# A change to a kernel

A Trainium2 kernel in raw Bass. Each change is traced through the code before it is run; then its result is given, and at the end why.

## The inputs

From the reference program:

~~~python
kernel_name = 'mk_perceiver_d2_seqx_r8_9d4441'
~~~

The reference program's inputs, by name, type and shape:

~~~text
x: float32 [128, 32, 128]
ctx_1024: float32 [128, 257, 128]
L0_xattn_Wk: float32 [128, 128]
L0_xattn_Wv: float32 [128, 128]
L0_xattn_bv: float32 [128]
L0_xattn_Wq: float32 [128, 128]
L0_xattn_bq: float32 [128]
L0_xattn_Wo: float32 [128, 128]
L0_xattn_bo: float32 [128]
L0_attn_Wq: float32 [128, 128]
L0_attn_bq: float32 [128]
L0_attn_Wk: float32 [128, 128]
L0_attn_bk: float32 [128]
L0_attn_Wv: float32 [128, 128]
L0_attn_bv: float32 [128]
L0_attn_Wpos: float32 [128, 128]
L0_attn_Wf: float32 [128, 128]
L0_attn_bf: float32 [128]
L0_attn_u: float32 [16, 8]
L0_attn_v: float32 [16, 8]
L0_attn_gamma: float32 [128]
L0_attn_beta: float32 [128]
L0_ffn_Wg: float32 [128, 8]
L0_ffn_alpha: float32 [8]
L0_ffn_ln_w: float32 [8, 128]
L0_ffn_ln_b: float32 [8, 128]
L0_ffn_fc1_w: float32 [8, 128, 512]
L0_ffn_fc1_b: float32 [8, 512]
L0_ffn_fc2_w: float32 [8, 512, 128]
L0_ffn_fc2_b: float32 [8, 128]
L1_xattn_Wq: float32 [128, 128]
L1_xattn_Wk: float32 [128, 128]
L1_xattn_Wv: float32 [128, 128]
L1_xattn_Wo: float32 [128, 128]
L1_xattn_bo: float32 [128]
L1_attn_w_q: float32 [128, 128]
L1_attn_w_k: float32 [128, 32]
L1_attn_w_v: float32 [128, 32]
L1_attn_w_o: float32 [128, 128]
L1_attn_norm_w: float32 [128]
L1_ffn_router_w: float32 [8, 128]
L1_ffn_w1: float32 [8, 128, 512]
L1_ffn_w2: float32 [8, 512, 128]
~~~

## The kernel

This version passes the check below. Parts that the changes do not touch are left out, as marked.

~~~python
from contextlib import ExitStack
import numpy as np
import concourse.bass as bass
from concourse import mybir
from concourse.alu_op_type import AluOpType as ALU
F32 = mybir.dt.float32
I32 = mybir.dt.int32
U32 = mybir.dt.uint32
ACT = mybir.ActivationFunctionType
AX = mybir.AxisListType
DS = bass.ds
P = 128
D = 128
SEQS, LEN = 128, 32
CTX = 257
B4 = P // LEN
TILES = SEQS // B4
HALF = TILES // 2
H, HD = 16, 8
G, H4 = 4, 4
KC = 86
CHUNKS = ((0, 86), (86, 86), (172, 85))
E, F, FC = 8, 512, 4
TOPK = 2
TOKENS = SEQS * LEN
REGION = TOKENS + P
SPARE = E * REGION
WIDTH = D + 1
# ... lines 29 to 33 left out
AROUND = 8
C_ID, C_M16, C_M4G, C_M4P, C_R4 = 0, 128, 144, 148, 152
C_CAUSAL, C_ROPE, C_PE, C_IOTA = 184, 216, 248, 280
C_TRI, C_ONES = 288, 416
C_JOB, C_BASE = 544, 544 + JOBS
C_DEST, C_PAD = C_BASE + E, C_BASE + E + TOPK * TILES
# ... lines 40 to 46 stand in the diff
    c[:, C_ID:C_ID + P] = np.eye(P)
    c[p, C_M16 + p // HD] = 1.0
    c[p, C_M4G + (p // HD) % H4] = 1.0
    c[p, C_M4P + p // LEN] = 1.0
    c[p, C_R4 + p % LEN] = 1.0
    i, j = p[:, None] % LEN, np.arange(LEN)[None, :]
    c[:, C_CAUSAL:C_CAUSAL + LEN] = np.where(j <= i, 0.0, MASKED)
    d = np.arange(HD)
    theta = np.power(np.float32(10000.0), (-2.0 * (d // 2) / HD).astype(np.float32)).astype(np.float32)
    ang = np.arange(LEN, dtype=np.float32)[:, None] * theta[None, :]
# ... lines 57 to 62 stand in the diff
    pe[:, 0::2], pe[:, 1::2] = np.sin(pa), np.cos(pa)
    c[:, C_PE:C_PE + LEN] = pe.T
    c[:, C_IOTA:C_IOTA + E] = np.arange(E)
    c[:, C_TRI:C_TRI + P] = (p[:, None] < p[None, :])
    c[:, C_ONES:C_ONES + P] = 1.0
    c[:, C_JOB:C_JOB + JOBS] = np.arange(JOBS) * P
    c[:, C_BASE:C_BASE + E] = np.arange(E) * REGION
    c[:, C_DEST:C_DEST + TOPK * TILES] = TOPK * p[:, None] + [TOPK * P * t + k for t in range(TILES) for k in range(TOPK)]
    c[:, C_PAD:C_PAD + PADS] = TOPK * TOKENS + P * np.arange(PADS) + p[:, None]
    c[:, C_SECOND:C_SECOND + P] = (p % 32 == 1)[:, None]
# ... lines 73 to 77 left out
class Tile:
    def __init__(self, step, p, stage, halves=HALF, unroll=2):
        self.half, self.par, self.unroll = step + (p - stage) // unroll, (p - stage) % unroll, unroll
        self.two = self.par % 2
        self.known = isinstance(step, int)
        self.live = not self.known or 0 <= self.half < halves
# ... lines 84 to 86 left out
    def cols(self, width=P):
        return DS(self.n * width, width) if not self.known else slice(self.n * width, (self.n + 1) * width)
    def nth(self, each=1):
        return (self.n + 1) * each
    def nth_of_pair(self, each=1):
        return (self.half + 1) * each
    def past(self, back=1):
        return not self.known or self.n >= back
# ... lines 95 to 98 left out
    def before(self, back=1, each=1):
        return (self.n + 1 - back) * each
def over_tiles(eng, stages, work, halves=HALF, unroll=2):
# ... lines 102 to 118 left out
        self.x_new = m.sem(name + "_x_new")
# ... lines 120 to 124 left out
    def dve(self, dve, t):
        m, nc = self.m, self.m.nc
        dve.wait_ge(self.x_new, t.nth())
        nc.vector.memset(m.gate[:, 0:1], 0.0)
        nc.vector.bn_stats(self.bnst[:, t.par, :], m.X[:, t.cols()]).then_inc(self.stats_done, 1)
        dve.wait_ge(self.stats_done, t.nth())
        if t.past(2):
            dve.wait_ge(self.pool_step, t.before(2, self.steps))
        nc.vector.memset(m.gate[:, 1:2], 0.0)
        nc.vector.bn_aggr(self.mv[:, t.par, :], self.bnst[:, t.par, :]).then_inc(self.mv_ready, 1)
# ... lines 135 to 176 left out
def normed(m, out, t, factor):
    return m.nc.vector.tensor_scalar(out, m.X[:, t.cols()], m.MEAN[:, t.cols(1)], factor[:, t.cols(1)],
                                     ALU.subtract, ALU.mult)
# ... lines 180 to 183 left out
def setup_pass(m):
# ... lines 185 to 188 left out
    evac = m.sem("fold_evacuated")
    zeroed = m.sem("setup_zeroed")
    last_done, last_stored = m.sem("setup_last_values"), m.sem("setup_last_stored")
    tail = Tail(m, "setup", [sinks(m, "z")])
# ... lines 193 to 196 left out
    with nc.Block() as block:
# ... lines 198 to 208 left out
        def _(pe):
            pe.wait_ge(loaded, 16 * len(loads))
            mm = nc.tensor.matmul
# ... lines 212 to 214 left out
            mm(m.ps[1][:, 0:D], ws["Wv0"][:, :], ws["Wo0T"][:, :], **one).then_inc(folded, 1)
            bias = [("bv0", "Wo0T", 0), ("bv_a", "Wf", 1), (None, None, 2)]
            for n, (vec, wt, row) in enumerate(bias):
                dst = m.ps[2 + n][:, 0:D]
                if vec:
                    k = m.colidx[vec]
                    mm(dst, m.cols[:, k:k + 1].broadcast_to([D, P]), ws[wt][:, :], start=True, stop=False)
                mm(dst, ones_row, m.rows[0:1, row * D:(row + 1) * D], start=not vec, stop=True).then_inc(folded, 1)
            mm(m.ps[5][:, 0:LEN], ws["Wpos"][:, :], c[:, C_PE:C_PE + LEN], **one).then_inc(folded, 1)
            mm(m.ps[6][:, 0:D], ws["ctx_last"][:, :], ws["WvT_x"][:, :], **one).then_inc(folded, 1)
        @block.vector
        def _(dve):
            nc.vector.memset(m.ptab[:, :, :], 0.0).then_inc(zeroed, 1)
            tail.dve_all(dve, x_in)
            dve.wait_ge(folded, 6)
            nc.vector.tensor_copy(m.last_values[:, :], m.ps[6][:, 0:D]).then_inc(last_done, 1)
            dve.wait_ge(zeroed, 1)
            s0 = float(D) ** -0.5
            nc.vector.tensor_scalar(m.M0[:, :], m.ps[0][:, 0:D], 1.0, None, ALU.mult).then_inc(evac, 1)
            nc.vector.tensor_scalar(m.c0[:, :], m.ps[0][:, D:D + 1], s0, None, ALU.mult).then_inc(evac, 1)
            nc.vector.tensor_copy(m.N0[:, :], m.ps[1][:, 0:D]).then_inc(evac, 1)
# ... lines 236 to 244 stand in the diff
        @block.gpsimd
        def _(pool):
            pool.wait_ge(loaded, 16 * len(loads))
            tail.pool_all(pool)
def cross_one_head(m):
# ... lines 250 to 252 left out
    s = {n: m.sem("p1_" + n) for n in (
        "zT_ps", "zT", "q_ps", "q", "scores", "maxed", "probs", "pT_ps", "pT", "o_ps", "o", "oT_ps", "oT", "y_ps",
        "recip", "xb", "z", "z2", "z2T_ps", "z2T", "q2_ps", "q2")}
    gamma, beta = m.colidx["gamma"], m.colidx["beta"]
    tail = Tail(m, "p1", [sinks(m, "ln")])
    ident = m.const[:, C_ID:C_ID + P]
    ps = m.ps
    s0 = float(D) ** -0.5
    with ExitStack() as own, nc.Block() as block:
        sb = lambda n, shape: own.enter_context(nc.sbuf_tensor("p1_" + n, shape, F32))
        ctxT = sb("ctxT", [P, 2, B4, CTX])
        ctxN = sb("ctxN", [KC, 2, B4, 3, D])
        z, o, zT, qT, oT = sb("z", [P, 2, D]), sb("o", [P, 2, D]), sb("zT", [P, 2, P]), sb("qT", [P, 2, P]), sb("oT", [P, 2, P])
        prob = sb("prob", [P, 2, CTX])
        pT = sb("pT", [KC, 2, 3, P])
        xb = sb("xb", [P, 2, D])
        z2, z2T = sb("z2", [P, 2, D]), sb("z2T", [P, 2, P])
        nmax, total, recip = sb("nmax", [P, 2]), sb("total", [P, 4]), sb("recip", [P, 2])
        STAGES = 9
        def bank_read(pe, a, b, read_a, read_b):
            if a.known and not a.live:
                pe.wait_ge(s[read_a], TILES)
# ... lines 275 to 279 left out
        def _(sp):
            def work(at):
                t = at(0)
                if t.live:
                    if t.past(2):
                        sp.wait_ge(s["scores"], t.before(2))
                    sp.dma_start(ctxT[:, t.par], m.ctxT_dram[:, t.cols(B4 * CTX)].rearrange(
                        "d (b k) -> d b k", k=CTX)).then_inc(ctx_in[t.par], 16)
                t = at(2)
                if t.live:
                    if t.past(2):
                        sp.wait_ge(s["o_ps"], t.before(2))
                    sp.dma_start(ctxN[:, t.par], m.ctxN_dram[DS(t.n, 1)].rearrange(
                        "a p (b c d) -> p (a b) c d", b=B4, c=3)).then_inc(rows_in[t.par], 16)
            over_tiles(sp, 2, work)
        @block.tensor
        def _(pe):
            def work(at):
                t = at(2)
                if t.live:
# ... lines 300 to 303 left out
                    for b in range(B4):
                        last = nc.tensor.matmul(ps[3 + t.par][b * LEN:(b + 1) * LEN, 0:CTX],
# ... lines 306 to 309 left out
                if t.live:
# ... lines 311 to 313 left out
                    for c, (k0, rows) in enumerate(CHUNKS):
                        last = nc.tensor.transpose(ps[5][:rows, c * P:(c + 1) * P], prob[:, t.par, k0:k0 + rows], ident)
# ... lines 316 to 321 left out
                    nc.tensor.matmul(ps[7][:, 0:D], oT[:, t.par, :], m.N0[:, :], start=True, stop=True).then_inc(s["y_ps"], 1)
# ... lines 323 to 327 left out
                    nc.tensor.matmul(ps[2][:, 0:P], m.M0[:, :], zT[:, t.par, :], start=True, stop=True).then_inc(s["q_ps"], 1)
# ... lines 329 to 337 left out
                    nc.tensor.transpose(ps[1][:, 0:P], o[:, t.par, :], ident).then_inc(s["oT_ps"], 1)
# ... lines 339 to 343 left out
                    nc.tensor.transpose(ps[0][:, 0:P], z[:, t.par, :], ident).then_inc(s["zT_ps"], 1)
# ... lines 345 to 362 left out
        def _(act):
            def work(at):
# ... lines 365 to 393 left out
                if t2.live:
                    if t2.past(2):
                        act.wait_ge(s["q2_ps"], t2.before(2))
                    nc.scalar.activation(z2T[:, t2.par, :], ps[0][:, P:2 * P], ACT.Identity,
                                         scale=m.cols[:, gamma:gamma + 1],
                                         bias=m.cols[:, beta:beta + 1]).then_inc(s["z2T"], 1)
# ... lines 400 to 415 left out
        def _(dve):
            def work(at):
# ... lines 418 to 435 left out
                    nc.vector.tensor_copy(pT[:KC, t.par, 0:2, :], ps[5][:KC, 0:2 * P]).then_inc(s["pT"], 1)
# ... lines 437 to 447 left out
                if t.live:
                    dve.wait_ge(tail.pool_step, t.nth(tail.steps))
                    if t.past(2):
                        dve.wait_ge(s["z2T_ps"], t.before(2))
                    normed(m, z2[:, t.par, :], t, m.RN).then_inc(s["z2"], 1)
            over_tiles(dve, STAGES, work)
        @block.gpsimd
        def _(pool):
            def work(at):
                t = at(4)
                if t.live:
                    if t.past(2):
                        pool.wait_ge(tail.x_new, t.before(2))
                    nc.gpsimd.tensor_tensor(xb[:, t.par, :], m.X[:, t.cols()], m.b0[:, :], ALU.add).then_inc(s["xb"], 1)
                t = at(6)
                if t.live:
                    tail.pool(pool, t)
            over_tiles(pool, STAGES, work)
def relative_scores(m):
    nc, ps = m.nc, m.ps
    done, moved, stored = m.sem("p3_done"), m.sem("p3_moved"), [m.sem(f"p3_stored{n}") for n in range(4)]
    moved_a = m.sem("p3_moved_a")
    with ExitStack() as own, nc.Block() as block:
        rows = own.enter_context(nc.sbuf_tensor("p3_rows", [P, 4, H * LEN], F32))
        @block.tensor
        def _(pe):
            for i in range(LEN):
# ... lines 475 to 477 left out
                last = nc.tensor.matmul(bank[:, :, 0:i + 1], m.QV[:, i::LEN], m.ptab[:, :, LEN - i:LEN + 1],
                                        start=True, stop=(i == LEN - 1))
                if i < LEN - 1:
                    last = nc.tensor.matmul(bank[:, :, i + 1:LEN], m.QV[:, i + 1::LEN], m.ptab[:, :, 0:LEN - 1 - i],
                                            start=False, stop=True)
                last.then_inc(done, 1)
        @block.vector
        def _(dve):
            for i in range(0, LEN, 2):
                dve.wait_ge(done, i + 1)
                if i >= 4:
                    dve.wait_ge(stored[i % 4], 16 * (i // 4))
                nc.vector.tensor_copy(rows[:, i % 4, :], ps[i % 8][:, :]).then_inc(moved, 1)
        @block.scalar
        def _(act):
            for i in range(1, LEN, 2):
                act.wait_ge(done, i + 1)
                if i >= 4:
                    act.wait_ge(stored[i % 4], 16 * (i // 4))
                nc.scalar.activation(rows[:, i % 4, :], ps[i % 8][:, :], ACT.Copy).then_inc(moved_a, 1)
        @block.sync
# ... lines 499 to 512 stand in the diff
    ident = c[:, C_ID:C_ID + P]
# ... lines 514 to 531 stand in the diff
            wk, wv = m.w["Wk_a"][:, :], m.w["Wv_a"][:, :]
        else:
            wk, wv = m.w["w_k"][:, :], m.w["w_v"][:, :]
# ... lines 535 to 550 stand in the diff
                sp.dma_start(m.bias[:, :].rearrange("p (e f) -> p e f", e=E)[:, :, 0:D],
                             m.a["b2"].rearrange("p (e d) -> p e d", e=E)).then_inc(s["experts_in"], 16)
                over_tiles(sp, 2, work)
# ... lines 554 to 571 stand in the diff
                    pe.wait_ge(s["zT"], t.nth())
# ... lines 573 to 601 stand in the diff
                    pe.wait_ge(s["v"], t.nth(H4))
                    if t.past():
# ... lines 604 to 633 stand in the diff
        def _(act):
            def work(at):
# ... lines 636 to 663 stand in the diff
                    act.wait_ge(s["ones"], 3)
                    if t.past(2):
                        act.wait_ge(s["o_ps"], t.before(2))
# ... lines 667 to 680 stand in the diff
                    else:
                        nc.scalar.activation(zT4[:, t.par], four, ACT.Copy,
                                             scale=col("norm_w")).then_inc(s["zT"], 1)
                t = at(3)
# ... lines 685 to 693 stand in the diff
                        w = m.w1[:, e * F:(e + 1) * F]
                        nc.scalar.activation(w, w, ACT.Copy, scale=m.ln_w[:, e:e + 1]).then_inc(s["scaled"], 1)
# ... lines 696 to 738 stand in the diff
                    if t.past(2):
# ... lines 740 to 749 stand in the diff
                        dve.wait_ge(s["shifted"], t.before(2))
                    nc.vector.tensor_reduce(mx[:, t.par, :], by_head(score[:, t.par, :]), AX.X,
# ... lines 752 to 792 stand in the diff
                    sc = by_head(score[:, t.par, :])
                    nc.gpsimd.tensor_tensor(sc, sc, mx[:, t.par, :].unsqueeze(2).broadcast_to([P, H, LEN]),
                                            ALU.subtract).then_inc(s["shifted"], 1)
                t = at(6)
                if t.live:
                    tail.pool(pool, t)
                t = at(4)
                if t.live:
                    if t.past(2):
                        pool.wait_ge(tail.x_new, t.before(2))
                    if relative:
                        more = m.bA[:, :]
                    else:
                        pool.wait_ge(s["zres"], t.nth())
                        more = zres[:, t.par, :]
                    nc.gpsimd.tensor_tensor(xb[:, t.par, :], m.X[:, t.cols()], more, ALU.add).then_inc(s["xb"], 1)
# ... lines 809 to 813 left out
def cross_many_heads(m):
    nc, ps, c = m.nc, m.ps, m.const
# ... lines 816 to 823 left out
    tail = Tail(m, "p6", [sinks(m, "z"), sinks(m, "rms")])
    ident = c[:, C_ID:C_ID + P]
    ones, second = c[:, C_ONES:C_ONES + P], c[:, C_SECOND:C_SECOND + P]
    s0 = float(D) ** -0.5
    quad = m.quad[:, :].rearrange("p (g n) -> p g n", g=G)
    with ExitStack() as own, nc.Block() as block:
        sb = lambda n, shape: own.enter_context(nc.sbuf_tensor("p6_" + n, shape, F32))
        ctxT = sb("ctxT", [P, 2, B4, CTX])
        z, zT, oT, xb = (sb(n, [P, 2, P]) for n in ("z", "zT", "oT", "xb"))
        q_all = sb("q_all", [P, 2, B4, H4, LEN])
        kT, v, vl = sb("kT", [P, B4, CTX]), sb("v", [P, B4, 2, P]), sb("vl", [P, 2, B4, LEN])
        nm, nmT, p_last = sb("nm", [P, 2, P]), sb("nmT", [P, 2, P]), sb("p_last", [P, B4, P])
        pT = sb("pT", [P, 2, G, 2 * P])
        masked = sb("masked", [P, 2, H4, LEN])
        halves, recip = sb("halves", [P, 2, LEN]), sb("recip", [P, LEN])
# ... lines 839 to 845 left out
        def past(t, b, back):
            return t.past_unit(b, back, B4)
        @block.sync
        def _(sp):
            def work(at):
                t = at(0)
                if t.live:
                    if t.past(2):
                        sp.wait_ge(joined.x_new, t.before(2))
                    sp.dma_start(y[:, t.par, :], results[t.cols(), :]).then_inc(y_in[t.par], 16)
                t = at(2)
                if t.live:
                    if t.past(2):
                        sp.wait_ge(s["v_ps"], t.before(2, B4))
                    sp.dma_start(ctxT[:, t.par], m.ctxT_dram[:, t.cols(B4 * CTX)].rearrange(
                        "d (b k) -> d b k", k=CTX)).then_inc(ctx_in[t.par], 16)
                    if t.past(2):
                        sp.wait_ge(s["sums_ps"], t.before(2, B4))
                    sp.dma_start(vl[0:P:LEN, t.par], last_values[:, DS(t.n, 1)].rearrange(
                        "g a b e -> g (a b) e")).then_inc(vl_in[t.par], 16)
# ... lines 866 to 870 left out
        def _(pe):
            mm = nc.tensor.matmul
            def scores(t, b):
# ... lines 874 to 877 left out
                for g in range(G):
                    rows = slice(32 * g, 32 * g + 32)
                    last = mm(quad[:, g, 0:CTX], q_all[rows, t.par, b], kT[rows, b, :],
                              start=True, stop=True, tile_position=(32 * g, 0))
                last.then_inc(s["scores"], 1)
            def scores_turned(t, b, following):
# ... lines 884 to 888 left out
                for n in range(2):
                    for g in range(G):
                        rows = slice(32 * g, 32 * g + 32)
# ... lines 892 to 970 left out
                        nc.tensor.transpose(ps[7][:, P:2 * P], z[:, nxt.par, :], ident).then_inc(s["zT_ps"], 1)
# ... lines 972 to 1046 left out
                nc.vector.tensor_copy(nm[:, b % 2, 0:P:32], quad[:, :, LAST]).then_inc(s["last"], 1)
# ... lines 1048 to 1115 left out
                        nc.gpsimd.tensor_tensor(xb[:, prev.par, :], m.X[:, prev.cols()], m.bX[:, :], ALU.add).then_inc(s["xb"], 1)
# ... lines 1117 to 1134 left out
def route(m, name, layer):
    nc, ps, c = m.nc, m.ps, m.const
# ... lines 1137 to 1139 left out
    SETS = 4
    scattered = [m.sem(name + f"_scattered{n}") for n in range(SETS)]
    ident = c[:, C_ID:C_ID + P]
    tri, ones = c[:, C_TRI:C_TRI + P], c[:, C_ONES:C_ONES + P]
# ... lines 1144 to 1148 left out
        sb = lambda n, shape, dt=F32: own.enter_context(nc.sbuf_tensor(name + "_" + n, shape, dt))
        z, zT, x = sb("z", [P, 2, P]), sb("zT", [P, 2, P]), sb("x", [P, SETS, TOPK, WIDTH])
# ... lines 1151 to 1154 left out
        cum, both = sb("cum", [P, 2, E]), sb("both", [P, 2, E])
# ... lines 1156 to 1162 left out
        full, before = sb("full", [P, E, TILES]), sb("before", [P, E, E])
# ... lines 1164 to 1189 left out
                    nc.tensor.transpose(ps[t.two][:, 0:P], z[:, t.two, :], ident).then_inc(s["zT_ps"], 1)
# ... lines 1191 to 1214 left out
            def work(at):
                t = at(2)
                if t.live:
                    act.wait_ge(s["logit_ps"], t.nth())
                    if t.past(2):
                        act.wait_ge(s["which"], t.before(2))
                    nc.scalar.activation(logits[:, t.two, :], ps[4 + t.two][:, 0:E], ACT.Copy).then_inc(s["logits"], 1)
                t = at(1)
                if t.live:
                    act.wait_ge(s["zT_ps"], t.nth())
                    if t.past(2):
                        act.wait_ge(s["logit_ps"], t.before(2))
                    nc.scalar.activation(zT[:, t.two, :], ps[t.two][:, 0:P], ACT.Copy).then_inc(s["zT"], 1)
                t = at(5)
                if t.live:
                    act.wait_ge(s["slotf"], t.nth())
                    if t.past(SETS):
                        act.wait_ge(scattered[t.par], t.half * 16 * TOPK)
                    nc.scalar.activation(slot[:, t.par, :], slotf[:, t.two, :], ACT.Copy).then_inc(s["slot"], 1)
                    where = c[:, C_DEST:C_DEST + TOPK * TILES][:, t.cols(TOPK)]
                    nc.scalar.activation(x[:, t.par, :, D], where, ACT.Copy).then_inc(s["dest"], 1)
# ... lines 1236 to 1299 left out
                    nc.vector.tensor_tensor(both[:, t.two, :], h[:, 0:E], h[:, E:2 * E], ALU.add).then_inc(s["both"], 1)
# ... lines 1301 to 1360 left out
            def work(at):
                t = at(6)
                if t.live:
                    pool.wait_ge(s["slot"], t.nth())
                    pool.wait_ge(s["x"], t.nth())
                    pool.wait_ge(s["dest"], t.nth())
                    if t.past():
                        pool.wait_ge(s["go"], t.before())
                    nc.gpsimd.tensor_tensor(tiny[:, :], c[:, 0:1], c[:, 0:1], ALU.mult).then_inc(s["go"], 1)
                    for k in range(TOPK):
                        nc.gpsimd.indirect_dma_start(
                            m.xs_dram[:, :], bass.IndirectOffsetOnAxis(ap=slot[:, t.par, k:k + 1], axis=0),
                            x[:, t.par, k, :], None).then_inc(scattered[t.par], 16)
# ... lines 1374 to 1376 left out
def experts(m, name, layer):
    nc, ps = m.nc, m.ps
    s = {n: m.sem(name + "_" + n) for n in ("xT_ps", "xT", "w", "h_ps", "h", "aT", "y_ps", "y", "dest", "go")}
    SETS = 8
# ... lines 1381 to 1385 left out
    ident = m.const[:, C_ID:C_ID + P]
    biased = layer == 0
    with ExitStack() as own, nc.Block() as block:
        sb = lambda n, shape: own.enter_context(nc.sbuf_tensor(name + "_" + n, shape, F32))
# ... lines 1390 to 1402 left out
            def work(at):
                t = at(0)
                if t.live:
                    if t.past(SETS):
                        sp.wait_ge(s["xT_ps"], t.before(SETS))
                        sp.wait_ge(s["dest"], t.before(SETS))
                    row = sp.value_load(m.job_row[0:1, t.cols(1)], min_val=0, max_val=SPARE + (E - 1) * P)
                    sp.dma_start(x[:, t.par, :], m.xs_dram[DS(row, P), :]).then_inc(x_in[t.par], 16)
# ... lines 1411 to 1413 left out
            def work(at):
                t = at(6)
                if t.live:
                    pool.wait_ge(s["y"], t.nth())
                    pool.wait_ge(s["dest"], t.nth())
                    if t.past():
                        pool.wait_ge(s["go"], t.before())
                    nc.gpsimd.tensor_tensor(tiny[:, :], m.const[:, 0:1], m.const[:, 0:1], ALU.mult).then_inc(s["go"], 1)
                    nc.gpsimd.indirect_dma_start(
                        m.ys_dram[:, :], bass.IndirectOffsetOnAxis(ap=dest[:, t.par:t.par + 1], axis=0),
                        y[:, t.par, :], None).then_inc(scattered[t.par], 16)
# ... lines 1425 to 1462 left out
            def work(at):
                t = at(3)
                if t.live:
                    act.wait_ge(s["h" if biased else "h_ps"], t.nth())
                    if t.past(2):
                        act.wait_ge(s["y_ps"], t.before(2))
                    nc.scalar.activation(aT[:, t.two, :], h[:, t.two, :] if biased else ps[2 + t.two][:, :],
                                         gelu).then_inc(s["aT"], 1)
                t = at(1)
                if t.live:
                    act.wait_ge(s["xT_ps"], t.nth())
                    if t.past(2):
                        act.wait_ge(s["h_ps"], t.before(2))
                    nc.scalar.activation(xT[:, t.two, :], ps[t.two][:, 0:P], ACT.Copy).then_inc(s["xT"], 1)
                    act.wait_ge(x_in[t.par], t.nth_of_pair(16))
                    if t.past(SETS):
                        act.wait_ge(scattered[t.par], t.half * 16)
                    nc.scalar.activation(dest[:, t.par:t.par + 1], x[:, t.par, D:D + 1], ACT.Copy).then_inc(s["dest"], 1)
# ... lines 1481 to 1515 left out
def combine(m, name):
# ... lines 1517 to 1520 left out
    x_new, stored = m.sem(name + "_x_new"), m.sem(name + "_stored")
    with ExitStack() as own, nc.Block() as block:
# ... lines 1523 to 1539 left out
        def _(dve):
            for n in range(TILES // GROUP):
                dve.wait_ge(y_in[n], 16)
                tiles = range(n * GROUP, (n + 1) * GROUP)
                for k, sem in ((0, added), (1, x_new)):
                    for t in tiles:
# ... lines 1546 to 1549 left out
                        nc.vector.scalar_tensor_tensor(x, y[:, t, k * D:(k + 1) * D], gates[:, g:g + 1], x, ALU.mult,
                                                       ALU.add).then_inc(sem, 1)
# ... lines 1552 to 1561 left out
def build(nc, a, out, upto=99):
    m = Chip()
    m.nc = nc
    with ExitStack() as ctx:
# ... lines 1566 to 1574 left out
        sb = lambda name, shape, dt=F32: ctx.enter_context(nc.sbuf_tensor("sb_" + name, shape, dt))
        m.quad = ctx.enter_context(nc.psum_tensor("quad", [P, 4 * 512], F32))
        m.ps = [m.quad[:, n * 512:(n + 1) * 512] for n in range(4)]
        m.ps += [ctx.enter_context(nc.psum_tensor(f"bank{n}", [P, 512], F32)) for n in range(4, 8)]
        m.X = sb("X", [P, TILES * D])
        m.MEAN, m.RZ, m.RN = sb("MEAN", [P, TILES]), sb("RZ", [P, TILES]), sb("RN", [P, TILES])
        m.const = sb("const", [P, C_ALL])
        m.bnst, m.mv, m.rstd = sb("bnst", [P, 2, 6]), sb("mv", [P, 2, 2]), sb("rstd", [P, 4])
        m.mv_all, m.factor = sb("mv_all", [P, 2 * TILES]), sb("factor", [P, TILES])
# ... lines 1584 to 1586 left out
        m.ptab = sb("ptab", [P, H, 1 + LEN])
        m.QV = sb("QV", [P, TILES * P])
        m.gates = sb("gates", [P, TILES, TOPK])
        m.b1, m.ln_w, m.ln_b = sb("b1", [P, E * FC]), sb("ln_w", [P, E]), sb("ln_b", [P, E])
        m.job_row, m.job_expert = sb("job_row", [P, JOBS], I32), sb("job_expert", [P, AROUND + JOBS + AROUND], I32)
        m.w1, m.w2 = sb("w1", [P, E * F]), sb("w2", [P, E * F])
        m.bias = sb("bias", [P, E * F])
        m.a = a
        m.bqu = sb("bqu", [P, 2])
        m.cols, m.rows = sb("cols", [P, len(COLS)]), sb("rows", [1, 3 * D])
        m.colidx = {n: k for k, n in enumerate(COLS)}
        m.c_bq0 = m.colidx["bq0"]
        m.w = {n: sb("w_" + n, [P, w]) for n, w in WEIGHTS.items()}
        m.setup_loads = [(m.const[:, :], a["const"]), (m.cols[:, :], a["cols"]), (m.rows[:, :], a["rows"])]
# ... lines 1601 to 1607 stand in the diff
        m.last_values = sb("last_values", [SEQS, D])
        m.out_dram = out.rearrange("(t b) i d -> t (b i) d", b=B4)
        passes = [setup_pass, cross_one_head, relative_scores, relative_attention,
                  experts_one, cross_many_heads, causal_attention, experts_two]
        for f in passes[:upto]:
            f(m)
            m.end_pass()
COLS = ("bq0", "bv0", "bv_a", "bq_a", "bk_a", "u", "v", "gamma", "beta", "norm_w")
# ... lines 1616 to 1618 left out
def lay_out(i):
# ... lines 1620 to 1622 left out
    padded = np.concatenate([ctx, np.zeros((SEQS, 1, D), np.float32)], 1)
# ... lines 1624 to 1653 left out
~~~

## The check

Each version is built for the chip and then run in the instruction-level simulator with its race detector on. The run must end, and the outputs must be finite and agree with the reference within bounds. A version can fail by a data race, a semaphore race, a deadlock, NaN or inf, wrong values, a read of memory that it has not written, or a refusal by the build. The simulator fills memory that was never written with NaN and refuses most reads of bytes that still belong to an earlier tile.

## Change 1, to the kernel above

~~~diff
--- before.py
+++ after.py
@@ -40,7 +40,8 @@
 C_POW = C_PAD + PADS
 C_Z, C_LN, C_RMS = C_POW + 1, C_POW + 3, C_POW + 5
 C_SECOND = C_POW + 7
-C_ALL = C_SECOND + P
+C_QROPE = C_SECOND + P
+C_ALL = C_QROPE + P
 def shape_constants():
     c = np.zeros((P, C_ALL), np.float32)
     p = np.arange(P)
@@ -57,6 +58,7 @@
     sign = np.where(np.arange(LEN) % 2 == 0, -1.0, 1.0)[:, None]
     rope = (np.cos(ang) + np.sin(ang) * sign).astype(np.float32)
     c[:, C_ROPE:C_ROPE + LEN] = rope.T[p % HD]
+    c[:, C_QROPE:C_QROPE + P] = (c[:, C_M4G:C_M4G + H4, None] * rope.T[p % HD][:, None, :]).reshape(P, P)
     inv = (1.0 / 10000.0 ** (np.arange(0.0, D, 2.0) / D)).astype(np.float32)
     pa = np.arange(LEN, dtype=np.float32)[:, None] * inv[None, :]
     pe = np.zeros((LEN, D), np.float32)
@@ -236,9 +238,10 @@
             for n, dst in enumerate((m.b0, m.bA, m.bX)):
                 nc.vector.tensor_copy(dst[:, :], m.ps[2 + n][:, 0:D]).then_inc(evac, 1)
             nc.vector.tensor_tensor(
-                m.ptab[:, :, 1:1 + LEN],
-                m.ps[5][:, 0:LEN].unsqueeze(1).broadcast_to([P, H, LEN]),
-                c[:, C_M16:C_M16 + H].unsqueeze(2).broadcast_to([P, H, LEN]), ALU.mult).then_inc(evac, 1)
+                m.ptab[:, :, 1:1 + LEN].rearrange("p (h g) j -> p h g j", g=G),
+                m.ps[5][:, 0:LEN].unsqueeze(1).unsqueeze(1).broadcast_to([P, H4, G, LEN]),
+                c[:, C_M16:C_M16 + H].rearrange("p (g h) -> p h g", g=G).unsqueeze(3).broadcast_to(
+                    [P, H4, G, LEN]), ALU.mult).then_inc(evac, 1)
             for k, (a, b) in enumerate(((m.colidx["bq_a"], m.colidx["u"]), (m.colidx["bq_a"], m.colidx["v"]))):
                 nc.vector.tensor_tensor(m.bqu[:, k:k + 1], m.cols[:, a:a + 1], m.cols[:, b:b + 1],
                                         ALU.add).then_inc(evac, 1)
@@ -499,14 +502,15 @@
         def _(sp):
             for i in range(LEN):
                 sp.wait_ge(moved_a if i % 2 else moved, i // 2 + 1)
-                sp.dma_start(m.bd_dram[:, i, :], rows[:, i % 4, :]).then_inc(stored[i % 4], 16)
+                sp.dma_start(m.bd_dram[:, :, i, :], rows[:, i % 4, :].rearrange(
+                    "p (h n) -> p h n", h=H4)).then_inc(stored[i % 4], 16)
             for n in range(4):
                 sp.wait_ge(stored[n], 16 * (LEN // 4))
 def self_attention(m, name, relative):
     nc, ps, c = m.nc, m.ps, m.const
     s = {n: m.sem(name + "_" + n) for n in (
-        "z", "zT_ps", "zT", "qk_ps", "v_ps", "q", "k", "v", "k_dve", "k_pool", "scores", "summed", "maxed",
-        "shifted", "probs", "pT_ps", "pT", "o_ps", "recip", "o", "oT_ps", "oT", "y_ps", "xb", "zres", "ones",
+        "z", "zT_ps", "zT", "qk_ps", "v_ps", "q_sum", "q", "k", "v", "scores", "summed", "maxed",
+        "shifted", "probs", "pT", "o_ps", "recip", "o", "oT_ps", "oT", "y_ps", "xb", "zres", "ones",
         "experts_in", "b1_ps", "scaled")}
     bd_in = [m.sem(name + "_bd_in_a"), m.sem(name + "_bd_in_b")]
     tail = Tail(m, name, [sinks(m, "z")] + ([sinks(m, "ln")] if relative else []))
@@ -514,18 +518,20 @@
     col = lambda n: m.cols[:, m.colidx[n]:m.colidx[n] + 1]
     scale = float(D if relative else HD) ** -0.5
     STAGES = 5
-    BY_DVE = 3 if relative else 2
-    BY_POOL = B4 - BY_DVE
+    quad = m.quad[:, :].rearrange("p (g n) -> p g n", g=G)
+    zT_ps, oT_ps = ps[4][:, 0:P], ps[4][:, P:2 * P]
+    q_ps, k_ps, q2_ps = ps[5][:, 0:P], ps[5][:, P:2 * P], ps[5][:, 2 * P:3 * P]
+    v_ps, o_ps = ps[6], ps[7]
+    y_ps = quad[:, 0, P:2 * P]
     with ExitStack() as own, nc.Block() as block:
         sb = lambda n, shape: own.enter_context(nc.sbuf_tensor(name + "_" + n, shape, F32))
-        z, qT, kT = (sb(n, [P, 2, P]) for n in ("z", "qT", "kT"))
+        z, kT = (sb(n, [P, 2, P]) for n in ("z", "kT"))
+        q_all = sb("q_all", [P, 2, B4, H4, LEN])
         zT4 = sb("zT4", [P, 2, B4, H4, LEN])
-        k_all = sb("k_all", [P, 2, B4, H, LEN])
         v_all = sb("v_all", [P, 2, B4 * G, H4, HD + 1])
         bd = sb("bd", [P, 2, H * LEN])
-        score, prob = sb("score", [P, 2, H * LEN]), sb("prob", [P, 2, H * LEN])
+        score, prob, pT = (sb(n, [P, 2, H * LEN]) for n in ("score", "prob", "pT"))
         mx, recip = sb("mx", [P, 2, H]), sb("recip", [P, 2, H])
-        pT = sb("pT", [P, 2, G, P])
         o, oT, xb, zres = (sb(n, [P, 2, P]) for n in ("o", "oT", "xb", "zres"))
         wq = m.w["Wq_a" if relative else "w_q"][:, :]
         if relative:
@@ -535,16 +541,18 @@
         wo = m.w["Wf" if relative else "w_o"][:, :]
         rope = c[:, C_ROPE:C_ROPE + LEN].unsqueeze(1).broadcast_to([P, B4, LEN])
         by_seq = lambda ap: ap.rearrange("p (b i) -> p b i", i=LEN)
-        by_head = lambda ap: ap.rearrange("p (h j) -> p h j", j=LEN)
+        by_head = lambda ap: ap.rearrange("p (n j) -> p n j", j=LEN)
+        by_group = lambda ap: ap.rearrange("p (b g j) -> p g b j", b=B4, g=G)
         @block.sync
         def _(sp):
+            by_rows = m.bd_dram.rearrange("s h i n -> s (h i) n")
             def work(at):
                 t = at(2)
                 if t.live:
                     if t.past(2):
                         sp.wait_ge(s["summed"], t.before(2))
-                    sp.dma_start(bd[:, t.par, :], m.bd_dram.rearrange("s i n -> (s i) n")[t.cols(), :]
-                                 ).then_inc(bd_in[t.par], 16)
+                    sp.dma_start(bd[:, t.par, :].rearrange("p (b n) -> p b n", b=B4),
+                                 by_rows[t.cols(B4)].rearrange("b p n -> p b n")).then_inc(bd_in[t.par], 16)
             if relative:
                 for dst, src in ((m.w1, "w1_0"), (m.w2, "w2_0"), (m.ln_w, "ln_wT"), (m.ln_b, "ln_bT"), (m.b1, "b1_T")):
                     sp.dma_start(dst[:, :], m.a[src]).then_inc(s["experts_in"], 16)
@@ -554,18 +562,21 @@
                 sp.wait_ge(s["experts_in"], 16 * 6)
         @block.tensor
         def _(pe):
+            mm = nc.tensor.matmul
             def work(at):
                 t = at(3)
                 if t.live:
                     pe.wait_ge(s["q"], t.nth())
-                    pe.wait_ge(s["k_dve"], t.nth(BY_DVE))
-                    pe.wait_ge(s["k_pool"], t.nth(BY_POOL))
-                    if t.past(2):
-                        pe.wait_ge(s["summed"], t.before(2))
+                    pe.wait_ge(s["k"], t.nth())
+                    if t.past():
+                        pe.wait_ge(s["summed"], t.before())
+                    if t.past(3):
+                        pe.wait_ge(tail.x_new, t.before(3))
                     for b in range(B4):
-                        last = nc.tensor.matmul(ps[3 + t.par][b * LEN:(b + 1) * LEN, :],
-                                                qT[:, t.par, b * LEN:(b + 1) * LEN], k_all[:, t.par, b],
-                                                start=True, stop=True, tile_position=(0, b * LEN))
+                        for g in range(G):
+                            rows, keys = slice(32 * g, 32 * g + 32), slice(b * LEN, (b + 1) * LEN)
+                            last = mm(quad[:, g, keys], q_all[rows, t.par, b], kT[rows, t.par, keys],
+                                      start=True, stop=True, tile_position=(32 * g, 0))
                     last.then_inc(s["scores"], 1)
                 t = at(1)
                 if t.live:
@@ -573,29 +584,33 @@
                     if t.past():
                         pe.wait_ge(s["q"], t.before())
                         pe.wait_ge(s["k"], t.before())
-                    nc.tensor.matmul(ps[1][:, 0:P], wq, zT4[:, t.par, :, 0, :], start=True, stop=True)
-                    nc.tensor.matmul(ps[1][:, P:2 * P], wk, zT4[:, t.par, :, 0, :], start=True, stop=True).then_inc(s["qk_ps"], 1)
-                t = at(4)
-                if t.live:
-                    pe.wait_ge(s["probs"], t.nth())
-                    if t.past():
-                        pe.wait_ge(s["pT"], t.before())
-                    for g in range(G):
-                        last = nc.tensor.transpose(ps[5][:, g * P:(g + 1) * P], prob[:, t.par, g * P:(g + 1) * P], ident)
-                    last.then_inc(s["pT_ps"], 1)
+                    mm(q_ps, wq, zT4[:, t.par, :, 0, :], start=True, stop=True)
+                    mm(k_ps, wk, zT4[:, t.par, :, 0, :], start=True, stop=True).then_inc(s["qk_ps"], 1)
+                t = at(5)
+                if t.live:
+                    pe.wait_ge(s["o"], t.nth())
+                    if at(1).live:
+                        pe.wait_ge(s["zT"], at(1).nth())
+                    nc.tensor.transpose(oT_ps, o[:, t.par, :], ident).then_inc(s["oT_ps"], 1)
                 t = at(2)
                 if t.live:
                     if t.past():
                         pe.wait_ge(s["v"], t.before(1, H4))
                     for b in range(B4):
-                        last = nc.tensor.matmul(ps[2][:, b * D:(b + 1) * D], zT4[:, t.par, b], wv, start=True, stop=True)
+                        last = mm(v_ps[:, b * D:(b + 1) * D], zT4[:, t.par, b], wv, start=True, stop=True)
                     last.then_inc(s["v_ps"], 1)
                 t = at(5)
                 if t.live:
-                    pe.wait_ge(s["o"], t.nth())
+                    pe.wait_ge(s["oT"], t.nth())
+                    if at(3).live:
+                        pe.wait_ge(s["summed"], at(3).nth())
+                    mm(y_ps, oT[:, t.par, :], wo, start=True, stop=True).then_inc(s["y_ps"], 1)
+                t = at(0)
+                if t.live:
+                    pe.wait_ge(s["z"], t.nth())
                     if t.past():
-                        pe.wait_ge(tail.x_new, t.before())
-                    nc.tensor.transpose(ps[7][:, P:2 * P], o[:, t.par, :], ident).then_inc(s["oT_ps"], 1)
+                        pe.wait_ge(s["zT"], t.before())
+                    nc.tensor.transpose(zT_ps, z[:, t.par, :], ident).then_inc(s["zT_ps"], 1)
                 t = at(4)
                 if t.live:
                     pe.wait_ge(s["pT"], t.nth())
@@ -604,30 +619,20 @@
                         pe.wait_ge(s["o"], t.before())
                     for b in range(B4):
                         for g in range(G):
-                            w = H4 * (HD + 1)
-                            last = nc.tensor.matmul(ps[6][b * LEN:(b + 1) * LEN, g * w:(g + 1) * w],
-                                                    pT[:, t.par, g, b * LEN:(b + 1) * LEN],
-                                                    v_all[:, t.par, b * G + g], start=True, stop=True,
-                                                    tile_position=(0, b * LEN))
+                            w, n = H4 * (HD + 1), b * G + g
+                            last = mm(o_ps[b * LEN:(b + 1) * LEN, g * w:(g + 1) * w],
+                                      pT[:, t.par, n * LEN:(n + 1) * LEN], v_all[:, t.par, n],
+                                      start=True, stop=True, tile_position=(0, b * LEN))
                     last.then_inc(s["o_ps"], 1)
-                t = at(5)
-                if t.live:
-                    pe.wait_ge(s["oT"], t.nth())
-                    nc.tensor.matmul(ps[7][:, 0:D], oT[:, t.par, :], wo, start=True, stop=True).then_inc(s["y_ps"], 1)
-                t = at(0)
-                if t.live:
-                    pe.wait_ge(s["z"], t.nth())
-                    if t.past():
-                        pe.wait_ge(s["zT"], t.before())
-                    nc.tensor.transpose(ps[0][:, 0:P], z[:, t.par, :], ident).then_inc(s["zT_ps"], 1)
-                t = at(0)
+                t = at(1)
                 if relative and t.known and t.n in range(TILES, TILES + E // 2):
                     pe.wait_ge(s["experts_in"], 16 * 6)
-                    pe.wait_ge(s["zT"], TILES)
+                    pe.wait_ge(s["q"], TILES)
+                    pe.wait_ge(s["k"], TILES)
                     for e in range(2 * (t.n - TILES), 2 * (t.n - TILES) + 2):
                         for k in range(e * FC, (e + 1) * FC):
-                            last = nc.tensor.matmul(ps[0][:, k:k + 1], m.w1[:, k * P:(k + 1) * P], m.ln_b[:, e:e + 1],
-                                                    start=True, stop=True)
+                            last = mm(ps[5][:, k:k + 1], m.w1[:, k * P:(k + 1) * P], m.ln_b[:, e:e + 1],
+                                      start=True, stop=True)
                         last.then_inc(s["b1_ps"], 1)
             over_tiles(pe, STAGES, work)
         @block.scalar
@@ -636,28 +641,16 @@
                 t = at(1)
                 if t.live and relative:
                     act.wait_ge(s["qk_ps"], t.nth())
+                    nc.scalar.activation(q2_ps, q_ps, ACT.Identity, bias=m.bqu[:, 0:1]).then_inc(s["q_sum"], 1)
                     if t.past(2):
                         act.wait_ge(s["scores"], t.before(2))
-                    nc.scalar.activation(qT[:, t.par, :], ps[1][:, 0:P], ACT.Identity,
-                                         bias=m.bqu[:, 0:1]).then_inc(s["q"], 1)
-                    if t.past(2):
-                        act.wait_ge(s["k_dve"], t.before(2, BY_DVE))
-                        act.wait_ge(s["k_pool"], t.before(2, BY_POOL))
-                    nc.scalar.activation(kT[:, t.par, :], ps[1][:, P:2 * P], ACT.Identity,
-                                         bias=col("bk_a")).then_inc(s["k"], 1)
-                t = at(4)
-                if t.live:
-                    act.wait_ge(s["pT_ps"], t.nth())
-                    if t.past(2):
-                        act.wait_ge(s["o_ps"], t.before(2))
-                    nc.scalar.activation(pT[:, t.par], ps[5][:, :].rearrange("p (g n) -> p g n", g=G),
-                                         ACT.Copy).then_inc(s["pT"], 1)
+                    nc.scalar.activation(kT[:, t.par, :], k_ps, ACT.Identity, bias=col("bk_a")).then_inc(s["k"], 1)
                 t = at(5)
                 if t.live:
                     act.wait_ge(s["oT_ps"], t.nth())
                     if t.past(2):
                         act.wait_ge(s["y_ps"], t.before(2))
-                    nc.scalar.activation(oT[:, t.par, :], ps[7][:, P:2 * P], ACT.Copy).then_inc(s["oT"], 1)
+                    nc.scalar.activation(oT[:, t.par, :], oT_ps, ACT.Copy).then_inc(s["oT"], 1)
                 t = at(2)
                 if t.live:
                     act.wait_ge(s["v_ps"], t.nth())
@@ -667,14 +660,14 @@
                     for h in range(H4):
                         rows = slice(h * LEN, (h + 1) * LEN)
                         nc.scalar.activation(v_all[rows, t.par, :, h, 0:HD],
-                                             ps[2][rows, :].rearrange("p (n h d) -> p n h d", h=H4, d=HD)[:, :, h, :],
+                                             v_ps[rows, :].rearrange("p (n h d) -> p n h d", h=H4, d=HD)[:, :, h, :],
                                              ACT.Copy).then_inc(s["v"], 1)
                 t = at(0)
                 if t.live:
                     act.wait_ge(s["zT_ps"], t.nth())
                     if t.past(2):
                         act.wait_ge(s["v_ps"], t.before(2))
-                    four = by_seq(ps[0][:, 0:P]).unsqueeze(2).broadcast_to([P, B4, H4, LEN])
+                    four = by_seq(zT_ps).unsqueeze(2).broadcast_to([P, B4, H4, LEN])
                     if relative:
                         nc.scalar.activation(zT4[:, t.par], four, ACT.Identity, scale=col("gamma"),
                                              bias=col("beta")).then_inc(s["zT"], 1)
@@ -685,9 +678,9 @@
                 if t.live:
                     act.wait_ge(s["shifted"], t.nth())
                     if t.past(2):
-                        act.wait_ge(s["pT_ps"], t.before(2))
+                        act.wait_ge(s["pT"], t.before(2))
                     nc.scalar.activation(prob[:, t.par, :], score[:, t.par, :], ACT.Exp, scale=scale).then_inc(s["probs"], 1)
-                t = at(1)
+                t = at(2)
                 if relative and t.known and t.n in range(TILES, TILES + E // 2):
                     for e in range(2 * (t.n - TILES), 2 * (t.n - TILES) + 2):
                         act.wait_ge(s["b1_ps"], e + 1)
@@ -696,43 +689,24 @@
             over_tiles(act, STAGES, work)
         @block.vector
         def _(dve):
-            def spread(t, b):
-                return nc.vector.tensor_tensor(
-                    k_all[:, t.par, b], kT[:, t.par, b * LEN:(b + 1) * LEN].unsqueeze(1).broadcast_to([P, H, LEN]),
-                    c[:, C_M16:C_M16 + H].unsqueeze(2).broadcast_to([P, H, LEN]), ALU.mult)
             nc.vector.memset(v_all[:, :, :, :, :], 0.0).then_inc(s["ones"], 1)
             dve.wait_ge(s["ones"], 1)
             for par in range(2):
                 nc.vector.tensor_copy(v_all[:, par, :, :, HD], c[:, C_M4P:C_M4P + H4].unsqueeze(1).broadcast_to(
                     [P, B4 * G, H4])).then_inc(s["ones"], 1)
-            def work(at):
-                t = at(2)
-                if t.live:
-                    dve.wait_ge(s["k"], t.nth())
-                    if t.past(2):
-                        dve.wait_ge(s["scores"], t.before(2))
-                    for b in range(BY_DVE):
-                        spread(t, b).then_inc(s["k_dve"], 1)
+            four_heads = [P, B4, H4, LEN]
+            if relative:
+                queries = q2_ps
+                factor = c[:, C_M4G:C_M4G + H4].unsqueeze(1).unsqueeze(3).broadcast_to(four_heads)
+            else:
+                queries = q_ps
+                factor = c[:, C_QROPE:C_QROPE + P].rearrange("p (h i) -> p h i", h=H4).unsqueeze(1).broadcast_to(four_heads)
+            def work(at):
                 t = at(0)
                 if t.live:
                     if t.past(2):
                         dve.wait_ge(s["zT_ps"], t.before(2))
                     normed(m, z[:, t.par, :], t, m.RN).then_inc(s["z"], 1)
-                t = at(4)
-                if t.live and not relative:
-                    if t.past(2):
-                        dve.wait_ge(s["xb"], t.before(2))
-                    normed(m, zres[:, t.par, :], t, m.RZ).then_inc(s["zres"], 1)
-                t = at(1)
-                if t.live and not relative:
-                    dve.wait_ge(s["qk_ps"], t.nth())
-                    if t.past(2):
-                        dve.wait_ge(s["scores"], t.before(2))
-                        dve.wait_ge(s["k_pool"], t.before(2, BY_POOL))
-                    nc.vector.tensor_tensor(by_seq(qT[:, t.par, :]), by_seq(ps[1][:, 0:P]), rope,
-                                            ALU.mult).then_inc(s["q"], 1)
-                    nc.vector.tensor_tensor(by_seq(kT[:, t.par, :]), by_seq(ps[1][:, P:2 * P]), rope,
-                                            ALU.mult).then_inc(s["k"], 1)
                 t = at(3)
                 if t.live:
                     dve.wait_ge(s["scores"], t.nth())
@@ -740,10 +714,11 @@
                         dve.wait_ge(s["probs"], t.before(2))
                     if relative:
                         dve.wait_ge(bd_in[t.par], t.nth_of_pair(16))
-                        more = by_head(bd[:, t.par, :])
+                        more = by_group(bd[:, t.par, :])
                     else:
-                        more = c[:, C_CAUSAL:C_CAUSAL + LEN].unsqueeze(1).broadcast_to([P, H, LEN])
-                    nc.vector.tensor_tensor(by_head(score[:, t.par, :]), by_head(ps[3 + t.par][:, :]), more,
+                        more = c[:, C_CAUSAL:C_CAUSAL + LEN].unsqueeze(1).unsqueeze(1).broadcast_to([P, G, B4, LEN])
+                    nc.vector.tensor_tensor(by_group(score[:, t.par, :]),
+                                            quad[:, :, 0:P].rearrange("p g (b j) -> p g b j", b=B4), more,
                                             ALU.add).then_inc(s["summed"], 1)
                     dve.wait_ge(s["summed"], t.nth())
                     if t.past(2):
@@ -752,41 +727,50 @@
                                             ALU.max).then_inc(s["maxed"], 1)
                 t = at(4)
                 if t.live:
+                    dve.wait_ge(s["probs"], t.nth())
+                    if t.past(2):
+                        dve.wait_ge(s["o_ps"], t.before(2))
+                    nc.vector.transpose(pT[:, t.par, :], prob[:, t.par, :]).then_inc(s["pT"], 1)
+                t = at(1)
+                if t.live:
+                    dve.wait_ge(s["q_sum" if relative else "qk_ps"], t.nth())
+                    if t.past(2):
+                        dve.wait_ge(s["scores"], t.before(2))
+                    nc.vector.tensor_tensor(q_all[:, t.par], by_seq(queries).unsqueeze(2).broadcast_to(four_heads),
+                                            factor, ALU.mult).then_inc(s["q"], 1)
+                    if not relative:
+                        nc.vector.tensor_tensor(by_seq(kT[:, t.par, :]), by_seq(k_ps), rope, ALU.mult).then_inc(s["k"], 1)
+                t = at(4)
+                if t.live and not relative:
+                    if t.past(2):
+                        dve.wait_ge(s["xb"], t.before(2))
+                    normed(m, zres[:, t.par, :], t, m.RZ).then_inc(s["zres"], 1)
+                t = at(5)
+                if t.live:
+                    dve.wait_ge(s["y_ps"], t.nth())
+                    dve.wait_ge(s["xb"], t.nth())
+                    nc.vector.tensor_tensor(m.X[:, t.cols()], y_ps, xb[:, t.par, :], ALU.add).then_inc(tail.x_new, 1)
+                    tail.dve(dve, t)
+                t = at(4)
+                if t.live:
                     dve.wait_ge(s["o_ps"], t.nth())
                     if t.past(2):
                         dve.wait_ge(s["oT_ps"], t.before(2))
-                    heads = ps[6][:, 0:H * (HD + 1)].rearrange("p (h n) -> p h n", n=HD + 1)
+                    heads = o_ps[:, 0:H * (HD + 1)].rearrange("p (h n) -> p h n", n=HD + 1)
                     nc.vector.reciprocal(recip[:, t.par, :], heads[:, :, HD]).then_inc(s["recip"], 1)
                     dve.wait_ge(s["recip"], t.nth())
                     nc.vector.tensor_tensor(o[:, t.par, :].rearrange("p (h d) -> p h d", d=HD), heads[:, :, 0:HD],
                                             recip[:, t.par, :].unsqueeze(2).broadcast_to([P, H, HD]),
                                             ALU.mult).then_inc(s["o"], 1)
-                t = at(5)
-                if t.live:
-                    dve.wait_ge(s["y_ps"], t.nth())
-                    dve.wait_ge(s["xb"], t.nth())
-                    nc.vector.tensor_tensor(m.X[:, t.cols()], ps[7][:, 0:D], xb[:, t.par, :],
-                                            ALU.add).then_inc(tail.x_new, 1)
-                    tail.dve(dve, t)
             over_tiles(dve, STAGES, work)
             if relative:
                 dve.wait_ge(s["b1_ps"], E)
                 nc.vector.tensor_tensor(m.bias[:, :].rearrange("p (e f) -> p e f", e=E)[:, :, D:D + FC],
-                                        ps[0][:, 0:E * FC].rearrange("p (e f) -> p e f", f=FC),
+                                        ps[5][:, 0:E * FC].rearrange("p (e f) -> p e f", f=FC),
                                         m.b1[:, :].rearrange("p (e f) -> p e f", f=FC), ALU.add).then_inc(s["scaled"], 1)
         @block.gpsimd
         def _(pool):
             def work(at):
-                t = at(2)
-                if t.live:
-                    pool.wait_ge(s["k"], t.nth())
-                    if t.past(2):
-                        pool.wait_ge(s["scores"], t.before(2))
-                    for b in range(BY_DVE, B4):
-                        nc.gpsimd.tensor_tensor(
-                            k_all[:, t.par, b],
-                            kT[:, t.par, b * LEN:(b + 1) * LEN].unsqueeze(1).broadcast_to([P, H, LEN]),
-                            c[:, C_M16:C_M16 + H].unsqueeze(2).broadcast_to([P, H, LEN]), ALU.mult).then_inc(s["k_pool"], 1)
                 t = at(3)
                 if t.live:
                     pool.wait_ge(s["maxed"], t.nth())
@@ -1601,7 +1585,7 @@
         m.setup_loads += [(m.w[n][:, :], a[n]) for n in WEIGHTS]
         m.x_dram = a["x"].rearrange("(t b) i d -> t (b i) d", b=B4)
         m.ctxT_dram, m.ctxN_dram = a["ctxT"], a["ctxN"]
-        m.bd_dram = nc.dram_tensor("bd_scores", [SEQS, LEN, H * LEN], F32).ap()
+        m.bd_dram = nc.dram_tensor("bd_scores", [SEQS, H4, LEN, G * LEN], F32).ap()
         m.xs_dram = nc.dram_tensor("expert_inputs", [SPARE + E * P, WIDTH], F32).ap()
         m.ys_dram = nc.dram_tensor("expert_outputs", [TOPK * TOKENS + PADS * P, D], F32).ap()
         m.vl_dram = nc.dram_tensor("last_values", [SEQS, D], F32).ap()
~~~

### Trace

1. The diff, in order.
- Constants: `C_QROPE`, 128 columns, is added; `C_ALL` grows by 512 bytes per partition.
- `setup_pass`: `ptab` heads go from (g h) to (h g).
- `relative_scores` and `bd_dram`: shape becomes [SEQS, H4, LEN, G*LEN], and the store is split by h.
- `self_attention`, names: `k_dve`, `k_pool`, `pT_ps` go and `q_sum` comes. `qT`, `k_all` go and `q_all` comes. Banks: scores 0-3, y in bank 0, zT/oT in 4, q/k/q2 in 5, v in 6, o in 7.
- SP: `bd` is loaded per sequence. PE: the score matmuls become row tiles, the prob transpose goes, and the order changes.
- ACT: `q2_ps` is written in PSUM and the pT copy goes. DVE: a 32x32 transpose and `q_all` come. Pool: the key spread goes. The b1 work moves to bank 5, one stage later.

2. `C_QROPE`: `C_M4G` is filled before it. [P,4,1] times [P,1,32] reshapes to [P,128] as (h,i). At p=9, h=1, only columns 32-63 hold rope for row 9%8=1. This matches the `"p (h i)"` view. Net space falls in this pass: `k_all` was 16 KiB and `qT` 1 KiB, against 4 KiB for `q_all`.

3. Does the head order agree? Score rows `32*g` hold heads 4g..4g+3. `q_all[rows, t.par, b]` is [32,(h,i)], so output partition h*32+i and columns b*32+j land in bank g. `by_group(score)` stores them at (b,g,j). `ptab` entry h*4+g carries mask column g*4+h, so `rows` is (h,g,j). The store `"p (h n)"` puts n=(g,j) at [s,h,i]. The load by `by_rows[t.cols(B4)]` takes four sequences and gives partition (h,i), columns (b,g,j). For tile 3, rows 12..15 are read. The layouts agree. The causal mask depends on p%32=i, which also holds.

4. `nc.vector.transpose(pT, prob)`: the Trainium skill on VectorE states that this path transposes 32x32 blocks independently. Block (h, n=b*4+g) becomes pT[h*32+j, n*32+i]. The o matmul contracts this with `v_all[:, t.par, n]`, whose rows h*32+j carry head h only in column block h, with the ones from `C_M4P`. The output is b*32+i by (g,h,d). The sums are right, and every byte of pT is written before `s["pT"]`.

5. Score banks. Each row tile g has its own bank, so different row tiles never share one. Four `start=True` matmuls per bank use disjoint columns and none accumulates, so clearing the bits does no harm. PE waits `summed` of n-1 before rewriting.

6. Can y in bank 0 meet scores? At p=10, scores are tile 7 and wait `x_new >= 5`, which covers tile 4, the y of p=9. Then y of tile 5 waits `summed` for tile 7. At p=3 tile 0 needs no wait. At p=35 scores are dead, and y of tile 30 has no direct wait for tile 29's read. It waits `o` of tile 30, and DVE issues that after `tail.dve` for tile 29, which holds `dve.wait_ge(self.x_new, t.nth())`. This closes the gap.

7. Bank 4. oT of p-5 waits `zT` of tile p-1, the last zT written. The next zT transpose follows `pe.wait_ge(s["oT"], t.nth())`. At p=33, `at(1)` is dead, but `zT` reached 32 at p=32's qk. ACT alone reads this bank, so it is clean.

8. Bank 5, relative pass. PE qk of n waits `q` and `k` of n-1. `q` comes after DVE's read of `q2_ps`, and `k` after ACT's read. ACT's q2 write waits `qk_ps` of n, hence the previous q. PE against readers is ordered.
Do ACT and DVE meet there? After `q_sum`, DVE reads `q2_ps` while ACT may read `k_ps`, and no wait orders the two reads. The Trainium skill on PSUM counts simultaneous reads by two engines of one bank and quadrant as a collision on silicon. The bytes are disjoint and neither access writes, so no data dependency is broken. Whether the simulator's detector flags read with read is not printed. It remains a risk.

9. Reuse of doubled buffers. `q_all` and `kT` wait `scores` n-2. `prob` waits `pT` n-2, `pT` waits `o_ps` n-2, `score` waits `probs` n-2, and `bd` waits `summed` n-2. `zres` waits `xb` n-2, and `o` waits `oT_ps` n-2. The removed `k_pool` waits guarded only `k_all` and `kT`'s spread readers, which are gone.

10. Deadlock at p=10. PE scores 7 need q, k 7 from p=8, summed 6 and x_new 4 from p=9. qk 9 needs zT 9 from p=9. oT 5 needs o 5 from p=9. y 5 needs summed 7, near the head of DVE's p=10 list. o_ps 6 needs pT 6, whose probs come from ACT at p=9. DVE then runs pT 6, q 9, y 5, o 6, with y before o on both engines. Filling at p=0..4 skips the dead tiles. No cycle appears.

11. b1. PE writes bank 5 at tiles 32..35 of `at(1)`, p=33..36, after `q` and `k` reach 32. ACT scales at `at(2)`, p=34..37. DVE reads after `b1_ps` reaches 8. The body of `over_tiles` is left out; that it reaches p=37 on ACT is likely.

12. Operands. `quad[:, :, 0:P]` in four-dimensional form, `ptab`'s view and `q_all` each have three free dimensions. Each DVE instruction has at most one tensor from PSUM. ACT writes PSUM in fp32. The DMA sides are [128,4,128] with contiguous last runs. All are legal on the printed rules.

13. Weighing: layout, reuse and order all close. The riskiest new access is `y_ps` in bank 0, closed by `pe.wait_ge(tail.x_new, t.before(3))` and the wait on `summed`. The unordered pair of reads in bank 5 is the one open point. The forecast is a pass, with a bank conflict as the alternative.

Verdict before the run: it passes the check (chance of passing: 75 in 100).

### Result

The version failed with a data race.

~~~text
PsumBankConflict: PSUM bank conflict (core 0): DVE READ(bank5) and the earlier Activation READ(bank5) both use PSUM bank 5, partitions 0-31, and nothing orders them: the earlier instruction is Activation instruction #243 and engine DVE is only synchronized with Activation instructions through #242.
Prior Instruction I-3065 : ACT Activation out=[dt.float32@p4_kT_set:[[256, 128], [1, 128]]] in=[dt.float32@bank5_set+128:[[512, 128], [1, 128]], dt.float32@sb_cols_set+4:[[10, 128], [1, 1]], 1, 0] func=ActivationFunctionType.Identity  update:S[p4_k]++1
Current Instruction I-3317 : DVE TensorTensor wait:S[p4_q_sum]>=1 out=[dt.float32@p4_q_all_set:[[1024, 128], [1, 512]]] in=[dt.float32@bank5_set+256:[[512, 128], [32, 4], [0, 4], [1, 32]], dt.float32@sb_const_set+144:[[967, 128], [0, 4], [1, 4], [0, 32]]] op=AluOpType.mult  update:S[p4_q]++1
~~~

## Trying a fix

Step 8 found it: Activation #243 (I-3065) reads `k_ps`, DVE I-3317 reads `q2_ps`, both in bank 5, and `p4_q_sum` orders DVE only through #242. The DVE read must also wait for `p4_k`, which ACT raises without needing this `q`.

~~~diff
--- before.py
+++ after.py
@@ -735,4 +735,6 @@
                 if t.live:
                     dve.wait_ge(s["q_sum" if relative else "qk_ps"], t.nth())
+                    if relative:
+                        dve.wait_ge(s["k"], t.nth())
                     if t.past(2):
                         dve.wait_ge(s["scores"], t.before(2))
~~~

The DVE read now follows both ACT accesses to bank 5, and the next ACT access follows `q` through PE's next `qk_ps`. ACT's `k` waits only for `qk_ps` and `scores` two tiles back, which DVE awaits too, so no cycle is added. Counts and space stay as they were. The causal pass has no ACT access to bank 5. The remaining risk is a second fault hidden behind this one, likely in timing or values. Chance of passing: 86 in 100.

The patched version passed the check.

The run confirms that one added wait, on `s["k"]` in the relative pass, orders the two bank 5 reads; the patched version was not run on a chip. The patch cures the fault and keeps the whole change. It gives up the overlap between ACT's `kT` copy and DVE's `q_all` product of the same tile. `q_sum` stays as a second wait, although `k` comes later in the same ACT queue.

## Why change 1 failed

The deciding rule is in the message and on the Trainium skill's PSUM page: two engines may not use one bank and quadrant together, reads against reads included.

A chip would be harmed wherever the reads overlap: the skill reports `PSUM_COLLISION` and mostly wrong data for ScalarE and VectorE reads of one bank and quadrant. This kernel's own overlap is not run on a chip.

The old kernel was protected because its relative DVE and Pool key spreads read `kT` in SBUF, and only ACT read `ps[1]`.

The trace in hindsight. Step 8 went wrong in its conclusion. It found the exact pair, stated that "no wait orders the two reads", and cited the collision rule. It then left the pair as no more than a risk, on the ground that "The bytes are disjoint and neither access writes, so no data dependency is broken".

That reason does not bear on a bank rule, and the skill includes disjoint columns of one bank. The printed lines were enough: `q_sum` was attached to the first ACT instruction, `act.wait_ge(s["scores"], t.before(2))` gives no order against the current DVE read, and DVE waited for nothing from this tile's `k`.

Step 13 repeated the error by ranking `y_ps` in bank 0 as the riskiest new access and calling the pair in bank 5 merely open. Its claim that layout, reuse and order "all close" was false for order, on the trace's own evidence in step 8. The bank 0 chain in step 6 does hold on recount.

To carry over. When a change brings a second engine to a PSUM bank, pair each of its accesses with every access by another engine to the same bank and quadrant, later reads of other columns included, and check that waits order each pair one way or the other. Disjoint bytes or two reads do not close the question.
